# A change to a kernel

A Trainium2 kernel in raw Bass. Each change is traced through the code before it is run; then its result is given, and at the end why.

## The inputs

From the reference program:

~~~python
kernel_name = 'mk_adj_preln_d2_adj_r2_984c3d'
~~~

The reference program's inputs, by name, type and shape:

~~~text
x: float32 [32, 256, 128]
adj: float32 [256, 256]
L0_gnn_W1: float32 [256, 128]
L0_gnn_b1: float32 [256]
L0_gnn_g1: float32 [256]
L0_gnn_be1: float32 [256]
L0_gnn_W2: float32 [128, 256]
L0_gnn_b2: float32 [128]
L0_gnn_g2: float32 [128]
L0_gnn_be2: float32 [128]
L1_gnn_Wg0: float32 [128, 128]
L1_gnn_bg0: float32 [128]
L1_gnn_Wg1: float32 [128, 128]
L1_gnn_bg1: float32 [128]
L1_gnn_Wih: float32 [4, 512, 128]
L1_gnn_Whh: float32 [4, 512, 128]
L1_gnn_bih: float32 [4, 512]
L1_gnn_bhh: float32 [4, 512]
~~~

## The kernel

This version passes the check below. Parts that the changes do not touch are left out, as marked.

~~~python
import concourse.bass as bass
from concourse import mybir
from contextlib import ExitStack
F32 = mybir.dt.float32
F32R = mybir.dt.float32r
ALU = mybir.AluOpType
ACT = mybir.ActivationFunctionType
AX = mybir.AxisListType
P = 128
KIB = 1024
def gnn_lstm_kernel(nc, x, adj, W1, b1, g1, be1, W2, b2, g2, be2,
                    Wg0, bg0, Wg1, bg1, Wih, Whh, bih, bhh, out):
    B, N, D = x.shape
    TT = N // P
    HH = W1.shape[0] // P
    GB = 4
    NG = B // GB
    GC = GB * N
    BANK = 512
    CHUNKS = NG // 2
    CB = 2 * GB
    SKIP = Wih.shape[0]
    GATES = Wih.shape[1] // P
    RG = TT * GB
    EPS = 1e-5
    R_B1, R_G1, R_BE1 = 0, HH, 2 * HH
    R_B2, R_G2, R_BE2 = 3 * HH, 3 * HH + 1, 3 * HH + 2
    R_BIH = 3 * HH + 3
    R_BHH = R_BIH + SKIP * GATES
    ROWS = R_BHH + SKIP * GATES
    ctx = ExitStack()
    with ctx:
        base = -(-nc.sbuf_base // 64) * 64
        def row_bytes(shape):
            n = 4
            for d in shape[1:]:
                n *= d
            return n
        def at(name, shape, dt, offset):
            return nc.alloc_sbuf_tensor_at(name, shape, dt, offset=base + offset)
        NMAT = 2 * SKIP - 1
        HALF = NG // 2
# ... lines 43 to 45 left out
        z1 = at("z1", [P, HH, NG, GC], F32, AT_Z)
        h_hi = at("h_hi", [P, NG, GC], F32R, AT_Z)
        h_lo = at("h_lo", [P, NG, GC], F32R, AT_Z + 32 * KIB)
        z2 = at("z2", [P, NG, GC], F32, AT_Z2)
        agg_hi = at("agg_hi", [P, 2, GC], F32R, AT_Z2)
# ... lines 51 to 67 left out
        cell = at("cell", [P, HALF, BANK], F32, AT_Z2 + 16 * KIB)
        h_sum = at("h_sum", [P, 2, GC], F32, AT_Z2 + 24 * KIB)
        wl_hi = at("wl_hi", [P, NMAT, GATES, P], F32R, AT_WL)
        wl_lo = at("wl_lo", [P, NMAT, GATES, P], F32R, AT_WL + NMAT * 2 * KIB)
# ... lines 72 to 83 left out
        raw_1 = at("raw_1", [P, HH, D], F32, AT_Z + 52 * KIB)
        ahat_t = at("ahat_t", [P, TT, N], F32, AT_Z + 54 * KIB)
        lnst1 = at("lnst1", [P, CHUNKS, 2 * RG, 6], F32, AT_Z + 60 * KIB)
        lnt1 = at("lnt1", [P, CHUNKS, 6, 2 * RG], F32, AT_Z + 62 * KIB)
        raw_l = at("raw_l", [P, NMAT, GATES, D], F32, AT_R)
        small = {"at": AT_SMALL}
        def sb(name, shape, dt=F32):
            t = at(name, shape, dt, small["at"])
            small["at"] += -(-row_bytes(shape) // 32) * 32
            return t
        ident = sb("ident", [P, P])
        ident_r = sb("ident_r", [P, P], F32R)
        adj_hi = sb("adj_hi", [P, TT, N], F32R)
        adj_lo = sb("adj_lo", [P, TT, N], F32R)
        wg_hi = sb("wg_hi", [P, 2, P], F32R)
        wg_lo = sb("wg_lo", [P, 2, P], F32R)
        bg_r = sb("bg_r", [P, 2, P], F32R)
        rs_rows = sb("rs_rows", [P, N], F32R)
        vec = sb("vec", [P, ROWS])
        lbias = sb("lbias", [P, SKIP * GATES])
        mv = sb("mv", [P, 3, 2])
        sc_a = sb("sc_a", [P, 3])
        sh_a = sb("sh_a", [P, 3])
        deg = sb("deg", [P, 5, TT])
        bnt = sb("bnt", [P, 4, HH])
        powers = sb("powers", [P, 2 * RG])
        lnst = sb("lnst", [P, 2, RG, 6])
        lnt = sb("lnt", [P, 2, 6, RG])
        rstd1 = sb("rstd1", [P, CHUNKS, 2 * RG])
        shift1 = sb("shift1", [P, CHUNKS, 2 * RG])
        rstd = sb("rstd", [P, 2, RG])
        shift = sb("shift", [P, 2, RG])
        ps = ctx.enter_context(nc.psum_tensor("ps", [P, 8, BANK], F32))
        def both(first):
            return ps[:, first:first + 2, :].rearrange("p a c -> p (a c)")
        def sem(name):
            return ctx.enter_context(nc.semaphore(name))
        ld_adj, ld_w1, ld_w, ld_vec, ld_bg, ld_lstm = (sem(n) for n in ("ld_adj", "ld_w1", "ld_w", "ld_vec", "ld_bg", "ld_lstm"))
        LOADS = [(0, GB), (GB, GB)] + [(c * CB, CB) for c in range(1, CHUNKS)]
        ld_x = [sem(f"ld_x{n}") for n in range(len(LOADS))]
        x_landed = sem("x_landed")
        const_ready = sem("const_ready")
        setup_ps = sem("setup_ps")
        setup_sb = sem("setup_sb")
        rs_ps = sem("rs_ps")
        rs_read = sem("rs_read")
        ident_ready = sem("ident_ready")
        wl_ps, wl_head, wl_done = sem("wl_ps"), sem("wl_head"), sem("wl_done")
        step = sem("step")
        pstep = sem("pstep")
        var_ready, root_ready = sem("var_ready"), sem("root_ready")
        st_ready, stat_ready = sem("st_ready"), sem("stat_ready")
        n_act = sem("n_act")
        agg_ps, agg_head, agg_tail = (sem(n) for n in ("agg_ps", "agg_head", "agg_tail"))
        z1_ps, z1_sb = sem("z1_ps"), sem("z1_sb")
        bn1_ready, bn2_ready = sem("bn1_ready"), sem("bn2_ready")
        hid_ready, z2_ps, z2_sb = sem("hid_ready"), sem("z2_ps"), sem("z2_sb")
        y_ready, y_ps, x1_ready = sem("y_ready"), sem("y_ps"), sem("x1_ready")
        n_ready, n_head, n_tail = sem("n_ready"), sem("n_head"), sem("n_tail")
        agg2_ps, agg2_head, agg2_tail = (sem(n) for n in ("agg2_ps", "agg2_head", "agg2_tail"))
        r_ps, r_head, r_tail = sem("r_ps"), sem("r_head"), sem("r_tail")
        u_ps, u_head, u_tail = sem("u_ps"), sem("u_head"), sem("u_tail")
        h_ps, h_head, h_tail = sem("h_ps"), sem("h_head"), sem("h_tail")
        gates_ps = sem("gates_ps")
        ig_ready, f_ready, o_ready = sem("ig_ready"), sem("f_ready"), sem("o_ready")
        c_ready, tc_ready, h_done = sem("c_ready"), sem("tc_ready"), sem("h_done")
        sum_ready, last_sum_ready = sem("sum_ready"), sem("last_sum_ready")
        out_ps, row_ready = sem("out_ps"), sem("row_ready")
        out_done = sem("out_done")
        def act_tiles(g):
            return RG // 2 if g < 2 else RG // 4
        LN_ROWS = [(first // CB, slice(first % CB // GB * RG, (first % CB + graphs) // GB * RG)) for first, graphs in LOADS]
        STEPS = []
        for w in range(1, SKIP + 1):
            count = N // w
            parts = -(-count * GB // BANK)
            for s in range(w):
                for c in range(parts):
                    STEPS.append((w, s, c * (count // parts), count // parts))
        LAST = len(STEPS) - 1
        BEHIND = (0, 0, 0, 0)
        TURN = (0, 1, 2, 3)
        ROWS_AFTER, ROWS_APART = 5, 2
        ORDER, due, units = [], [], 0
        rounds = (NG // HALF) * len(STEPS)
        for r in range(rounds + max(BEHIND)):
            for q in TURN:
                if 0 <= r - BEHIND[q] < rounds:
                    turn, n = divmod(r - BEHIND[q], len(STEPS))
                    ORDER.append((turn * HALF + q, n))
                    units += 1
                    if due and due[0][1] <= units:
                        ORDER.append((due.pop(0)[0], None))
                        due = [(g, max(at_unit, units + ROWS_APART)) for g, at_unit in due]
                    if n == LAST:
                        due.append((turn * HALF + q, units + ROWS_AFTER))
                        due.sort()
        AT_END = [g for g, _ in due]
        ORDER += [(g, None) for g in AT_END]
        assert [g for g, n in ORDER if n is None] == list(range(NG))
        UNIT = {}
        for g, n in ORDER:
            if n is not None:
                UNIT[g, n] = len(UNIT)
        def row_banks(g):
            if g in AT_END:
                first = 2 * (AT_END.index(g) % 4)
                return first, first + 1
            return 1, 5
        LAST_G = NG - 1
        SUMS = 2
        def slot_done(g, n):
            if n:
                return UNIT[g, n - 1] + 1
            return UNIT[g - HALF, LAST] + 1 if g >= HALF else 0
        def seq(t, g, w, s, first, count):
            v = t[:, g, :].rearrange("p (t b) -> p t b", b=GB)
            lo = first * w + s
            return v[:, lo:lo + (count - 1) * w + 1:w, :]
        block = ctx.enter_context(nc.Block())
        @block.sync
        def _(sp):
            def load_x(n):
                first, graphs = LOADS[n]
                for t in range(TT):
                    sp.dma_start(x_row[:, t, first:first + graphs, :],
                                 x[first:first + graphs, t * P:(t + 1) * P, :].rearrange("b p d -> p b d")
                                 ).then_inc(ld_x[n], 16)
            sp.dma_start(raw_a[:, :, :], adj.rearrange("(t p) m -> p t m", p=P)).then_inc(ld_adj, 16)
            load_x(0)
            load_x(1)
            sp.dma_start(raw_1[:, :, :], W1.rearrange("(k p) d -> p k d", p=P)).then_inc(ld_w1, 16)
            for n in range(2, len(LOADS)):
                load_x(n)
            for n in range(len(LOADS)):
                sp.wait_ge(ld_x[n], 16 * TT)
                sp.sem_inc(x_landed, 1)
            sp.dma_start(raw_2[:, :], W2).then_inc(ld_w, 16)
            sp.dma_start(raw_g[:, 0, :], Wg0).then_inc(ld_w, 16)
            sp.dma_start(raw_g[:, 1, :], Wg1).then_inc(ld_w, 16)
            for w in range(SKIP):
                sp.dma_start(raw_l[:, w, :, :], Wih[w].rearrange("(q p) d -> p q d", p=P)).then_inc(ld_lstm, 16)
            for w in range(1, SKIP):
                sp.dma_start(raw_l[:, SKIP + w - 1, :, :], Whh[w].rearrange("(q p) d -> p q d", p=P)).then_inc(ld_lstm, 16)
            sp.wait_ge(const_ready, 5)
            for q in (0, 32, 64):
                for layer, v in ((0, bg0), (1, bg1)):
                    sp.dma_start(raw_bg[q:q + 1, layer, :], v.rearrange("(k p) -> k p", p=P)).then_inc(ld_bg, 16)
            with sp.Fori(0, NG) as g:
                for t in range(TT):
                    sp.wait_ge(row_ready, g * TT + (t + 1))
                    sp.dma_start(out[bass.ds(g * GB, GB), t * P:(t + 1) * P, :].rearrange("b p d -> p b d"),
                                 x_row[:, t, bass.ds(g * GB, GB), :]).then_inc(out_done, 16)
            sp.wait_ge(out_done, 16 * TT * NG)
        @block.gpsimd
        def _(pool):
            pool.memset(ident[:, :], 0.0).then_inc(const_ready, 1)
            pool.wait_ge(const_ready, 1)
            pool.affine_select(out=ident[:, :], in_=ident[:, :], compare_op=ALU.not_equal, fill=1.0,
                               base=0, pattern=[[-1, P]], channel_multiplier=1).then_inc(const_ready, 1)
            pool.memset(raw_bg[:, :, :], 0.0).then_inc(const_ready, 1)
            pool.memset(ones[:, :], 1.0).then_inc(const_ready, 1)
            pool.memset(rs_rows[:, :].bitcast(F32), 0.0).then_inc(const_ready, 1)
            pool.memset(powers[:, :], -0.5).then_inc(const_ready, 1)
            pool.wait_ge(const_ready, 6)
            links = {"value": 0}
            def link(instruction):
                links["value"] = links["value"] + 1
                instruction.then_inc(pstep, 1)
                pool.wait_ge(pstep, links["value"])
            def root(n, dst, v):
                pool.wait_ge(var_ready, n + 1)
                pool.tensor_tensor(dst, v, powers[:, 0:v.shape[-1]], ALU.pow).then_inc(root_ready, 1)
            def layernorm_stats(n, stats, temps, rstd_, shift_):
                even, odd = stats[:, :, 1], stats[:, :, 4]
                mean2, diff, both_, sq, v4, less_mean2 = temps
                half_r = both_
                pool.wait_ge(st_ready, n + 1)
                pool.tensor_tensor(mean2, even, odd, ALU.add)
                pool.tensor_tensor(diff, even, odd, ALU.subtract)
                link(pool.tensor_tensor(both_, stats[:, :, 2], stats[:, :, 5], ALU.add))
                pool.tensor_tensor(sq, diff, diff, ALU.mult)
                pool.tensor_scalar(less_mean2, mean2, -1.0, None, ALU.mult)
                link(pool.tensor_scalar(v4, both_, 4.0 / D, 4.0 * EPS, ALU.mult, ALU.add))
                link(pool.tensor_tensor(v4, v4, sq, ALU.add))
                link(pool.tensor_tensor(half_r, v4, powers[:, 0:v4.shape[-1]], ALU.pow))
                pool.tensor_tensor(shift_, less_mean2, half_r, ALU.mult)
                pool.tensor_scalar(rstd_, half_r, 2.0, None, ALU.mult).then_inc(stat_ready, 1)
                pool.wait_ge(stat_ready, n + 1)
            def normalise(dst, n, g, rstd_, shift_):
                k = g % 2
                if g >= 2:
                    pool.wait_ge(n_head, n - 1)
                    pool.wait_ge(n_tail, n - 1)
                for m in range(RG - act_tiles(g)):
                    t, b = divmod(m, GB)
                    last = pool.tensor_scalar(dst[:, k, t, b, :], x_row[:, t, g * GB + b, :],
                                              rstd_[:, m:m + 1], shift_[:, m:m + 1], ALU.mult, ALU.add)
                last.then_inc(n_ready, 1)
            root(0, deg[:, 4, :], deg[:, 3, :])
            for n, (first, graphs) in enumerate(LOADS):
                c, rows = LN_ROWS[n]
                layernorm_stats(n, lnst1[:, c, rows, :], [lnt1[:, c, t, rows] for t in range(6)],
                                rstd1[:, c, rows], shift1[:, c, rows])
                for g in range(first // GB, (first + graphs) // GB):
                    rows = slice(g % 2 * RG, (g % 2 + 1) * RG)
                    normalise(normed, g, g, rstd1[:, c, rows], shift1[:, c, rows])
            root(1, bnt[:, 1, 0:HH], bnt[:, 0, 0:HH])
            root(2, bnt[:, 1, 0:1], bnt[:, 0, 0:1])
            for g in range(NG):
                k = g % 2
                layernorm_stats(len(LOADS) + g, lnst[:, k, :, :], [lnt[:, k, t, :] for t in range(6)], rstd[:, k, :], shift[:, k, :])
                normalise(normed2, NG + g, g, rstd[:, k, :], shift[:, k, :])
            for g in range(LAST_G):
                pool.wait_ge(h_done, UNIT[g, LAST] + 1)
                if g >= SUMS:
                    pool.wait_ge(out_ps, g - SUMS + 1)
                pool.tensor_tensor(h_sum[:, g % SUMS, :], h_hi[:, g, :].bitcast(F32), h_lo[:, g, :].bitcast(F32),
                                   ALU.add).then_inc(sum_ready, 1)
        @block.tensor
        def _(pe):
            def three(dst, w_hi, w_lo, m_hi, m_lo, start, stop):
                pe.matmul(dst, w_hi, m_hi, start=start, stop=False, skip_group_check=True)
                pe.matmul(dst, w_hi, m_lo, start=False, stop=False, skip_group_check=True)
                return pe.matmul(dst, w_lo, m_hi, start=False, stop=stop, skip_group_check=True)
            def aggregate(k, a_hi, a_lo, done):
                for b in range(GB):
                    for m in range(TT):
                        rows = slice((m * GB + b) * D, (m * GB + b + 1) * D)
                        last = three(ps[:, 2 * k + b // 2, (b % 2) * N:(b % 2 + 1) * N], s_hi[:, k, rows], s_lo[:, k, rows],
                                     a_hi[:, m, :], a_lo[:, m, :], m == 0 and b % 2 == 0, m == TT - 1)
                last.then_inc(done, 1)
            pe.wait_ge(const_ready, 5)
            pe.wait_ge(ld_adj, 16)
            for m in range(TT):
                for n in range(TT):
                    last = pe.transpose(ps[:, 0, m * N + n * P:m * N + (n + 1) * P],
                                        raw_a[:, n, m * P:(m + 1) * P], ident[:, :])
            last.then_inc(setup_ps, 1)
            pe.wait_ge(ld_w1, 16)
            for k in range(HH):
                last = pe.transpose(ps[:, 1, k * P:(k + 1) * P], raw_1[:, k, :], ident[:, :])
            last.then_inc(setup_ps, 1)
            pe.wait_ge(setup_sb, 2)
            for m in range(TT):
                for n in range(TT):
                    last = pe.transpose(ps[:, 4, m * N + n * P:m * N + (n + 1) * P],
                                        a_norm[:, n, m * P:(m + 1) * P], ident[:, :])
            last.then_inc(setup_ps, 1)
            pe.wait_ge(setup_sb, 3)
            with pe.Fori(0, CHUNKS) as i:
                for k in range(2):
                    pe.wait_ge(n_tail, 2 * i + k + 1)
                    pe.wait_ge(agg_tail, 2 * i + k + 1)
                    aggregate(k, ahat_hi, ahat_lo, agg_ps)
                for k in range(2):
                    pe.wait_ge(agg_tail, 2 + 2 * i + k + 1)
                    for hh in range(HH):
                        pe.wait_ge(z1_sb, 2 * (2 * i + k) + hh + 1)
                        for c in range(2):
                            cols = slice(c * BANK, (c + 1) * BANK)
                            last = three(ps[:, 4 + 2 * hh + c, :], w1_hi[:, hh, :], w1_lo[:, hh, :],
                                         agg_hi[:, k, cols], agg_lo[:, k, cols], True, True)
                        last.then_inc(z1_ps, 1)
            pe.wait_ge(ld_vec, 16 * 8)
            pe.wait_ge(z1_sb, 2 + 2 * NG)
            pe.transpose(ps[:, 5, 0:ROWS], raw_v[:, :], ident[0:ROWS, 0:ROWS]).then_inc(setup_ps, 1)
            pe.wait_ge(ld_w, 48)
            for k in range(HH):
                last = pe.transpose(ps[:, 6, k * P:(k + 1) * P], raw_2[:, k * P:(k + 1) * P], ident[:, :])
            last.then_inc(setup_ps, 1)
            for m in range(TT):
                last = pe.matmul(ps[:, 7, 0:N], ones[:, :], adj_t[:, m, :], start=m == 0, stop=m == TT - 1)
            last.then_inc(rs_ps, 1)
            def transpose_lstm(first, count):
                for n in range(first, first + count):
                    for q in range(GATES):
                        last = pe.transpose(ps[:, n % 4, q * P:(q + 1) * P], raw_l[:, n, q, :], ident[:, :])
                    last.then_inc(wl_ps, 1)
            pe.wait_ge(ld_lstm, 16 * NMAT)
            transpose_lstm(0, 4)
            pe.wait_ge(setup_sb, 4)
            pe.wait_ge(rs_read, 1)
            with pe.Fori(0, CHUNKS) as i:
                for k in range(2):
# ... lines 369 to 378 left out
            def rows_again(k, bank):
                for t in range(TT):
                    for b in range(GB):
                        last = pe.transpose(ps[:, bank + t, b * D:(b + 1) * D],
                                            y_col[:, k, b * N + t * P:b * N + (t + 1) * P], ident[:, :])
                last.then_inc(y_ps, 1)
# ... lines 385 to 390 left out
            def graph_layers(i, rows_too):
                def rows_ahead(k):
                    if rows_too:
                        pe.wait_ge(y_ready, 2 * i + 4 + k + 1)
                        pe.wait_ge(h_tail, 2 * i + k + 1)
                        rows_again(k, 4 + 2 * k)
                for k in range(2):
                    pe.wait_ge(n_tail, NG + 2 * i + k + 1)
                    aggregate(k, adj_hi, adj_lo, agg2_ps)
                    if k == 0:
                        rows_ahead(0)
                for k in range(2):
                    pe.wait_ge(agg2_tail, 2 * i + k + 1)
                    for c in range(2):
                        dst = ps[:, 2 * k + c, :]
                        for n in range(2):
                            pe.matmul(dst[:, n * N:(n + 1) * N], bg_r[:, 0, :], rs_rows[:, :], start=n == 0, stop=False,
                                      skip_group_check=True)
                        cols = slice(c * BANK, (c + 1) * BANK)
                        last = three(dst, wg_hi[:, 0, :], wg_lo[:, 0, :], s_hi[:, k, cols], s_lo[:, k, cols], False, True)
                    last.then_inc(r_ps, 1)
                    if k == 0:
                        rows_ahead(1)
                for k in range(2):
                    pe.wait_ge(r_tail, 2 * i + k + 1)
                    if rows_too:
                        pe.wait_ge(x1_ready, 2 * i + 4 + k + 1)
                    else:
                        pe.wait_ge(h_tail, 2 * i + k + 1)
                    for n in range(GB * TT):
                        cols = slice(n * P, (n + 1) * P)
                        dst = ps[:, 4 + 2 * k + n // 4, (n % 4) * P:(n % 4 + 1) * P]
                        pe.matmul(dst, r_hi[:, k, cols], wg_hi[:, 1, :], start=True, stop=False, skip_group_check=True)
                        pe.matmul(dst, r_hi[:, k, cols], wg_lo[:, 1, :], start=False, stop=False, skip_group_check=True)
                        last = pe.matmul(dst, r_lo[:, k, cols], wg_hi[:, 1, :], start=False, stop=True, skip_group_check=True)
                    last.then_inc(u_ps, 1)
                for k in range(2):
                    pe.wait_ge(u_tail, 2 * i + k + 1)
                    for c in range(2):
                        for n in range(2):
                            pe.matmul(ps[:, 4 + 2 * k + c, n * N:(n + 1) * N], bg_r[:, 1, :], rs_rows[:, :],
                                      start=n == 0, stop=False, skip_group_check=True)
                    for b in range(GB):
                        for m in range(TT):
                            cols = slice(b * N + m * P, b * N + (m + 1) * P)
                            last = three(ps[:, 4 + 2 * k + b // 2, (b % 2) * N:(b % 2 + 1) * N],
                                         s_hi[:, k, cols], s_lo[:, k, cols],
                                         adj_hi[:, m, :], adj_lo[:, m, :], False, m == TT - 1)
                    last.then_inc(h_ps, 1)
            with pe.Fori(0, CHUNKS - 2) as i:
                graph_layers(i, True)
            for i in range(CHUNKS - 2, CHUNKS):
                graph_layers(i, False)
            def unit(k, g, n):
                w, s, first, count = STEPS[n]
                cols, q = count * GB, g % HALF
                x_hi, x_lo = (seq(t, g, w, s, first, count) for t in (h_hi, h_lo))
                gates = (0, 2, 1, 3) if s else (0, 2, 3)
                if s == 0 and w > 1:
                    pe.wait_ge(h_done, slot_done(g, n))
                for f in gates:
                    last = three(ps[:, 4 * k + f, 0:cols], wl_hi[:, w - 1, f, :], wl_lo[:, w - 1, f, :],
                                 x_hi, x_lo, True, s == 0)
                if s:
                    pe.wait_ge(h_done, slot_done(g, n))
                    m_hi, m_lo = mid_hi[:, q, 0:cols], mid_lo[:, q, 0:cols]
                    for f in gates:
                        last = three(ps[:, 4 * k + f, 0:cols], wl_hi[:, SKIP + w - 2, f, :],
                                     wl_lo[:, SKIP + w - 2, f, :], m_hi, m_lo, False, True)
                last.then_inc(gates_ps, 1)
            def rows_out(g):
                if g == LAST_G:
                    pe.wait_ge(last_sum_ready, 1)
                else:
                    pe.wait_ge(sum_ready, g + 1)
                v = h_sum[:, g % SUMS, :].rearrange("p (t b) -> p b t", b=GB)
                for t in range(TT):
                    for b in range(GB):
                        last = pe.transpose(ps[:, row_banks(g)[t], b * D:(b + 1) * D], v[:, b, t * P:(t + 1) * P], ident[:, :])
                last.then_inc(out_ps, 1)
            held = {}
            for g, n in ORDER:
                if n is None:
                    banks_ = row_banks(g)
                else:
                    k = UNIT[g, n] % 2
                    banks_ = [4 * k + f for f in ((0, 1, 2, 3) if STEPS[n][1] else (0, 2, 3))]
                units_read = max((held[bank][0] for bank in banks_ if bank in held), default=0)
                rows_read = max((held[bank][1] for bank in banks_ if bank in held), default=0)
                if units_read:
                    pe.wait_ge(o_ready, units_read)
                if rows_read:
                    pe.wait_ge(row_ready, TT * rows_read)
                if n is None:
                    rows_out(g)
                else:
                    if UNIT[g, n] < 2:
                        pe.wait_ge(h_tail, 2 + (NG if UNIT[g, n] else 1))
                    unit(k, g, n)
                for bank in banks_:
                    unit_, rows_ = held.get(bank, (0, 0))
                    held[bank] = (unit_, g + 1) if n is None else (UNIT[g, n] + 1, rows_)
        @block.scalar
        def _(act):
            act.sem_inc(z1_sb, 2)
            for row, v in ((R_B1, b1), (R_G1, g1), (R_BE1, be1)):
                act.dma_start(raw_v[row:row + HH, :], v.rearrange("(k p) -> k p", p=P)).then_inc(ld_vec, 16)
            for row, v in ((R_B2, b2), (R_G2, g2), (R_BE2, be2)):
                act.dma_start(raw_v[row:row + 1, :], v.rearrange("(k p) -> k p", p=P)).then_inc(ld_vec, 16)
            for row, v in ((R_BIH, bih), (R_BHH, bhh)):
                act.dma_start(raw_v[row:row + SKIP * GATES, :], v.rearrange("w (q p) -> (w q) p", p=P)).then_inc(ld_vec, 16)
            def normalise(dst, n, i, k, rstd_, shift_, tiles):
                for m in range(RG - tiles, RG):
                    t, b = divmod(m, GB)
                    last = act.activation(dst[:, k, t, b, :], x_row[:, t, i * CB + (k * GB + b), :], ACT.Identity,
                                          bias=shift_[:, m:m + 1], scale=rstd_[:, m:m + 1])
                last.then_inc(n_act, 1)
                act.wait_ge(n_act, n + 1)
            def normalise_1(i, k, tiles):
                n = 2 * i + k
                rows = slice(k * RG, (k + 1) * RG)
                normalise(normed, n, i, k, rstd1[:, i, rows], shift1[:, i, rows], tiles)
            def normalise_2(i, k, tiles):
                n = 2 * i + k
                act.wait_ge(stat_ready, len(LOADS) + n + 1)
                normalise(normed2, NG + n, i, k, rstd[:, k, :], shift[:, k, :], tiles)
            def rows_head(src, n, k):
                act.wait_ge(n_ready, n + 1)
                act.activation(s_hi[:, k, :], src[:, k, :, :, :].rearrange("p t b d -> p (t b d)"),
                               ACT.Relu).then_inc(n_head, 1)
            for k in range(2):
                act.wait_ge(stat_ready, k + 1)
                normalise_1(0, k, act_tiles(k))
                rows_head(normed, k, k)
            def first_half(i, more):
                def hidden(k, hh):
                    act.wait_ge(z1_ps, 2 * (2 * i + k) + hh + 1)
                    act.activation(z1[:, hh, 2 * i + k, :], both(4 + 2 * hh), ACT.Copy).then_inc(z1_sb, 1)
                def next_tiles(k):
                    act.wait_ge(stat_ready, i + 3)
                    act.wait_ge(n_tail, 2 * i + k + 1)
                    normalise_1(i + 1, k, act_tiles(2))
# ... lines 533 to 549 left out
            def lstm_head(n, bank):
                act.wait_ge(wl_ps, n + 1)
                act.activation(wl_hi[:, n, :, :].rearrange("p q c -> p (q c)"), bank, ACT.Copy).then_inc(wl_head, 1)
# ... lines 553 to 563 left out
            def batchnormed(i, k):
                if i:
                    act.wait_ge(y_ps, 2 * i + k - 1)
                act.activation(y_col[:, k, :], z2[:, 2 * i + k, :], ACT.Identity,
                               bias=sh_a[:, 2:3], scale=sc_a[:, 2:3]).then_inc(y_ready, 1)
            def graph_layers(i, more, batch_too):
# ... lines 570 to 580 left out
                for k in range(2):
# ... lines 582 to 586 left out
                    if more:
                        rows_head(normed2, NG + 2 * i + 2 + k, k)
                    act.activation(h_hi[:, 2 * i + k, :].rearrange("p (t b) -> p t b", b=GB),
                                   both(4 + 2 * k).rearrange("p (b t) -> p t b", b=GB), ACT.Relu).then_inc(h_head, 1)
            for i in range(2):
# ... lines 592 to 600 left out
            def tanh_c(u, q, cols):
                act.wait_ge(c_ready, u + 1)
                act.activation(gate[:, q, 2, 0:cols], cell[:, q, 0:cols], ACT.Tanh).then_inc(tc_ready, 1)
            before = None
            for g, n in ORDER:
                if n is None:
                    continue
                w, s, first, count = STEPS[n]
                cols, q, u = count * GB, g % HALF, UNIT[g, n]
                if before and slot_done(g, n) == u:
                    tanh_c(*before)
                    before = None
                for f in (0, 2, 1, 3) if s else (0, 2, 3):
                    if f == 0:
                        act.wait_ge(gates_ps, u + 1)
                        if slot_done(g, n):
                            act.wait_ge(h_done, slot_done(g, n))
                    col = (w - 1) * GATES + f
                    last = act.activation(gate[:, q, f, 0:cols], ps[:, 4 * (u % 2) + f, 0:cols],
                                          ACT.Tanh if f == 2 else ACT.Sigmoid, bias=lbias[:, col:col + 1])
                    if f == 2:
                        last.then_inc(ig_ready, 1)
                        if before:
                            tanh_c(*before)
                    elif f == 1:
                        last.then_inc(f_ready, 1)
                last.then_inc(o_ready, 1)
                before = (u, q, cols)
            tanh_c(*before)
        @block.vector
        def _(dve):
# ... lines 632 to 634 left out
            def link(instruction):
                links["value"] = links["value"] + 1
                instruction.then_inc(step, 1)
                dve.wait_ge(step, links["value"])
            def split(head, tail, src):
                link(dve.tensor_copy(head, src))
                return dve.tensor_tensor(tail, src, head.bitcast(F32), ALU.subtract)
            def rows_tail(src, n, k):
                dve.wait_ge(n_head, n + 1)
                dve.scalar_tensor_tensor(out=s_lo[:, k, :], in0=src[:, k, :, :, :].rearrange("p t b d -> p (t b d)"),
                                         scalar=0.0, in1=s_hi[:, k, :].bitcast(F32), op0=ALU.max,
                                         op1=ALU.subtract).then_inc(n_tail, 1)
            def row_stats(i, k):
                for t in range(TT):
                    for b in range(GB):
                        last = dve.bn_stats(lnst[:, k, t * GB + b, :], x_row[:, t, i * CB + (k * GB + b), :])
                last.then_inc(st_ready, 1)
            def batchnorm_affine(n, stats, first, width, rows, done):
# ... lines 653 to 657 left out
                scale, shift_ = sc_a[:, first:first + width], sh_a[:, first:first + width]
                dve.tensor_scalar(v, var, EPS, None, ALU.add).then_inc(var_ready, 1)
                if n == 1:
                    dve.wait_ge(setup_ps, 4)
                    link(dve.tensor_copy(vec[:, :], ps[:, 5, 0:ROWS]))
                bias, gamma, beta = (vec[:, r:r + width] for r in rows)
                link(dve.tensor_tensor(mu, mean, bias, ALU.add))
                link(dve.tensor_tensor(d, bias, mu, ALU.subtract))
                dve.wait_ge(root_ready, n + 1)
                link(dve.tensor_tensor(scale, root, gamma, ALU.mult))
                link(dve.tensor_tensor(d, d, scale, ALU.mult))
                dve.tensor_tensor(shift_, d, beta, ALU.add).then_inc(done, 1)
            row, col, diag, total, dinv = (deg[:, k, :] for k in range(5))
            dve.wait_ge(const_ready, 5)
# ... lines 672 to 682 left out
            link(dve.reduce_sum(col, adj_t[:, :, :], axis=AX.X))
            link(dve.scalar_tensor_tensor(out=total, in0=row, scalar=1.0, in1=col, op0=ALU.add, op1=ALU.add))
            dve.tensor_tensor(total, total, diag, ALU.subtract).then_inc(var_ready, 1)
            link(dve.tensor_copy(a_norm[:, :, :], raw_a[:, :, :]))
            for t in range(TT):
                block_ = slice(t * P, (t + 1) * P)
                last = dve.tensor_tensor(a_norm[:, t, block_], a_norm[:, t, block_], ident[:, :], ALU.add)
            link(last)
            dve.wait_ge(root_ready, 1)
# ... lines 692 to 694 left out
            def load_stats(n, c, first, graphs):
                dve.wait_ge(x_landed, n)
                for b in range(first, first + graphs):
                    for t in range(TT):
                        m = (b // GB * TT + t) * GB + b % GB
                        last = dve.bn_stats(lnst1[:, c, m, :], x_row[:, t, c * CB + b, :])
                return last
# ... lines 702 to 715 left out
                def hidden_stats(k, hh):
                    dve.wait_ge(z1_sb, 2 + 2 * (2 * i + k) + hh + 1)
                    for c in range(2):
                        dve.bn_stats(st1[:, hh, 2 * (2 * i + k) + c, :],
                                     z1[:, hh, 2 * i + k, c * BANK:(c + 1) * BANK]).then_inc(step, 1)
# ... lines 721 to 751 left out
            dve.tensor_copy(bg_r[64:65, :, :], bg_l[64:65, :, :].bitcast(F32))
            dve.tensor_tensor(lbias[:, :], vec[:, R_BIH:R_BIH + SKIP * GATES], vec[:, R_BHH:R_BHH + SKIP * GATES], ALU.add)
            dve.tensor_copy(ident_r[:, :], ident[:, :])
            split(adj_hi[:, :, :], adj_lo[:, :, :], adj_t[:, :, :])
            dve.wait_ge(ld_w, 48)
            split(wg_hi[:, :, :], wg_lo[:, :, :], raw_g[:, :, :])
            def lstm_tail(n, bank):
                dve.wait_ge(wl_head, n + 1)
                dve.tensor_tensor(wl_lo[:, n, :, :].rearrange("p q c -> p (q c)"), bank,
                                  wl_hi[:, n, :, :].rearrange("p q c -> p (q c)").bitcast(F32),
                                  ALU.subtract).then_inc(wl_done, 1)
# ... lines 763 to 777 left out
            def add_rows(i, k, bank):
                dve.wait_ge(y_ps, 2 * i + k + 1)
                g4 = x_row[:, :, bass.ds(i * CB + k * GB, GB), :]
                dve.tensor_tensor(g4, ps[:, bank:bank + 2, :].rearrange("p t (b d) -> p t b d", b=GB), g4,
                                  ALU.add).then_inc(x1_ready, 1)
            def graph_layers(i, more, rows_too):
                for k in range(2):
                    dve.wait_ge(agg2_head, 2 * i + k + 1)
                    dve.tensor_tensor(s_lo[:, k, :], both(2 * k), s_hi[:, k, :].bitcast(F32),
                                      ALU.subtract).then_inc(agg2_tail, 1)
                    if more and k == 0:
                        row_stats(i + 1, 0)
                if rows_too:
                    add_rows(i + 2, 0, 4)
                for k in range(2):
                    dve.wait_ge(r_head, 2 * i + k + 1)
                    dve.scalar_tensor_tensor(out=r_lo[:, k, :], in0=both(2 * k), scalar=0.0,
                                             in1=r_hi[:, k, :].bitcast(F32), op0=ALU.max,
                                             op1=ALU.subtract).then_inc(r_tail, 1)
                    if rows_too and k == 0:
                        add_rows(i + 2, 1, 6)
                if more:
                    row_stats(i + 1, 1)
                for k in range(2):
                    dve.wait_ge(u_head, 2 * i + k + 1)
                    dve.tensor_tensor(s_lo[:, k, :], both(4 + 2 * k), s_hi[:, k, :].bitcast(F32),
                                      ALU.subtract).then_inc(u_tail, 1)
                for k in range(2):
                    if more:
                        rows_tail(normed2, NG + 2 * i + 2 + k, k)
                    dve.wait_ge(h_head, 2 * i + k + 1)
                    head = h_hi[:, 2 * i + k, :].rearrange("p (t b) -> p t b", b=GB)
                    dve.scalar_tensor_tensor(out=h_lo[:, 2 * i + k, :].rearrange("p (t b) -> p t b", b=GB),
                                             in0=both(4 + 2 * k).rearrange("p (b t) -> p t b", b=GB), scalar=0.0,
                                             in1=head.bitcast(F32), op0=ALU.max, op1=ALU.subtract).then_inc(h_tail, 1)
            for k in range(2):
                add_rows(0, k, 4 + 2 * k)
                dve.wait_ge(x1_ready, k + 1)
                row_stats(0, k)
            for k in range(2):
                add_rows(1, k, 2 * k)
            dve.wait_ge(x1_ready, 4)
            for k in range(2):
                rows_tail(normed2, NG + k, k)
            with dve.Fori(0, CHUNKS - 2) as i:
                graph_layers(i, True, True)
            graph_layers(CHUNKS - 2, True, False)
            graph_layers(CHUNKS - 1, False, False)
            def count(instruction):
                links["value"] = links["value"] + 1
                instruction.then_inc(step, 1)
                return links["value"]
            def h_product(g, n):
                o_, tc_ = (gate[:, g % HALF, f, 0:STEPS[n][3] * GB] for f in (3, 2))
                dve.wait_ge(tc_ready, UNIT[g, n] + 1)
                return count(dve.tensor_tensor(o_, o_, tc_, ALU.mult))
            def h_parts(g, n):
                w, s, first, windows = STEPS[n]
                q = g % HALF
                h_ = gate[:, q, 3, 0:windows * GB]
                if s < w - 1:
                    return mid_hi[:, q, 0:windows * GB], mid_lo[:, q, 0:windows * GB], h_
                hi, lo = (seq(t, g, w, s, first, windows) for t in (h_hi, h_lo))
                return hi, lo, h_.rearrange("p (t b) -> p t b", b=GB)
            def finish(g, n):
                h_there = h_product(g, n)
                hi, lo, h_ = h_parts(g, n)
                dve.wait_ge(step, h_there)
                head_there = count(dve.tensor_copy(hi, h_))
                dve.wait_ge(step, head_there)
                dve.tensor_tensor(lo, h_, hi.bitcast(F32), ALU.subtract).then_inc(h_done, 1)
            def add_result(g):
                dve.wait_ge(out_ps, g + 1)
                for t, bank in enumerate(row_banks(g)):
                    rows = x_row[:, t, g * GB:(g + 1) * GB, :]
                    dve.tensor_tensor(rows, ps[:, bank, :].rearrange("p (b d) -> p b d", b=GB), rows,
                                      ALU.add).then_inc(row_ready, 1)
            before = None
            forgets = 0
            for g, n in ORDER:
                if n is None:
                    if before and g in AT_END:
                        finish(*before)
                        before = None
                        dve.wait_ge(h_done, UNIT[LAST_G, LAST] + 1)
                        dve.wait_ge(out_ps, LAST_G - SUMS + 1)
                        dve.tensor_tensor(h_sum[:, LAST_G % SUMS, :], h_hi[:, LAST_G, :].bitcast(F32),
                                          h_lo[:, LAST_G, :].bitcast(F32), ALU.add).then_inc(last_sum_ready, 1)
                    add_result(g)
                    continue
                w, s, first, windows = STEPS[n]
                q, cols, u = g % HALF, windows * GB, UNIT[g, n]
                if before and slot_done(g, n) == u:
                    finish(*before)
                    before = None
                i_, f_, g_ = (gate[:, q, f, 0:cols] for f in range(3))
                c_ = cell[:, q, 0:cols]
                dve.wait_ge(ig_ready, u + 1)
                if s == 0:
                    dve.tensor_tensor(c_, i_, g_, ALU.mult).then_inc(c_ready, 1)
                else:
                    dve.tensor_tensor(i_, i_, g_, ALU.mult)
                if before:
                    h_there = h_product(*before)
                    hi, lo, h_ = h_parts(*before)
                if s:
                    forgets += 1
                    dve.wait_ge(f_ready, forgets)
                    kept_there = count(dve.tensor_tensor(f_, f_, c_, ALU.mult))
                if before:
                    dve.wait_ge(step, h_there)
                    head_there = count(dve.tensor_copy(hi, h_))
                if s:
                    dve.wait_ge(step, kept_there)
                    dve.tensor_tensor(c_, i_, f_, ALU.add).then_inc(c_ready, 1)
                if before:
                    dve.wait_ge(step, head_there)
                    dve.tensor_tensor(lo, h_, hi.bitcast(F32), ALU.subtract).then_inc(h_done, 1)
                before = (g, n)
            if before:
                finish(*before)
_INS = ['x', 'adj', 'L0_gnn_W1', 'L0_gnn_b1', 'L0_gnn_g1', 'L0_gnn_be1', 'L0_gnn_W2', 'L0_gnn_b2', 'L0_gnn_g2',
        'L0_gnn_be2', 'L1_gnn_Wg0', 'L1_gnn_bg0', 'L1_gnn_Wg1', 'L1_gnn_bg1', 'L1_gnn_Wih', 'L1_gnn_Whh',
        'L1_gnn_bih', 'L1_gnn_bhh']
def kernel(**inputs):
    import numpy as _np
    import concourse.bacc as _bacc
    from concourse import mybir as _mybir
    from concourse.bass_utils import run_bass_kernel_spmd as _run
    nc = _bacc.Bacc("TRN2", target_bir_lowering=False, num_devices=1)
    arrays, args = {}, []
    for name in _INS:
        a = _np.ascontiguousarray(inputs[name])
        arrays[f"in_{name}_dram"] = a
        args.append(nc.dram_tensor(f"in_{name}_dram", a.shape, _mybir.dt.from_np(a.dtype), kind="ExternalInput").ap())
    shape = arrays["in_x_dram"].shape
    args.append(nc.dram_tensor("out_0_dram", shape, _mybir.dt.from_np(_np.dtype("float32")), kind="ExternalOutput").ap())
    gnn_lstm_kernel(nc, *args)
    r = _run(nc, [arrays], core_ids=[0])
    return r.results[0]["out_0_dram"]
~~~

## The check

Each version is built for the chip and then run in the instruction-level simulator with its race detector on. The run must end, and the outputs must be finite and agree with the reference within bounds. A version can fail by a data race, a semaphore race, a deadlock, NaN or inf, wrong values, a read of memory that it has not written, or a refusal by the build. The simulator fills memory that was never written with NaN and refuses most reads of bytes that still belong to an earlier tile.

## Change 1, to the kernel above

~~~diff
--- before.py
+++ after.py
@@ -147,7 +147,7 @@
         gates_ps = sem("gates_ps")
         ig_ready, f_ready, o_ready = sem("ig_ready"), sem("f_ready"), sem("o_ready")
         c_ready, tc_ready, h_done = sem("c_ready"), sem("tc_ready"), sem("h_done")
-        sum_ready, last_sum_ready = sem("sum_ready"), sem("last_sum_ready")
+        sum_ready = sem("sum_ready")
         out_ps, row_ready = sem("out_ps"), sem("row_ready")
         out_done = sem("out_done")
         def act_tiles(g):
@@ -294,12 +294,6 @@
                 k = g % 2
                 layernorm_stats(len(LOADS) + g, lnst[:, k, :, :], [lnt[:, k, t, :] for t in range(6)], rstd[:, k, :], shift[:, k, :])
                 normalise(normed2, NG + g, g, rstd[:, k, :], shift[:, k, :])
-            for g in range(LAST_G):
-                pool.wait_ge(h_done, UNIT[g, LAST] + 1)
-                if g >= SUMS:
-                    pool.wait_ge(out_ps, g - SUMS + 1)
-                pool.tensor_tensor(h_sum[:, g % SUMS, :], h_hi[:, g, :].bitcast(F32), h_lo[:, g, :].bitcast(F32),
-                                   ALU.add).then_inc(sum_ready, 1)
         @block.tensor
         def _(pe):
             def three(dst, w_hi, w_lo, m_hi, m_lo, start, stop):
@@ -459,10 +453,7 @@
                                      wl_lo[:, SKIP + w - 2, f, :], m_hi, m_lo, False, True)
                 last.then_inc(gates_ps, 1)
             def rows_out(g):
-                if g == LAST_G:
-                    pe.wait_ge(last_sum_ready, 1)
-                else:
-                    pe.wait_ge(sum_ready, g + 1)
+                pe.wait_ge(sum_ready, g + 1)
                 v = h_sum[:, g % SUMS, :].rearrange("p (t b) -> p b t", b=GB)
                 for t in range(TT):
                     for b in range(GB):
@@ -846,6 +837,12 @@
                 head_there = count(dve.tensor_copy(hi, h_))
                 dve.wait_ge(step, head_there)
                 dve.tensor_tensor(lo, h_, hi.bitcast(F32), ALU.subtract).then_inc(h_done, 1)
+            def sum_parts(g):
+                dve.wait_ge(h_done, UNIT[g, LAST] + 1)
+                if g >= SUMS:
+                    dve.wait_ge(out_ps, g - SUMS + 1)
+                dve.tensor_tensor(h_sum[:, g % SUMS, :], h_hi[:, g, :].bitcast(F32), h_lo[:, g, :].bitcast(F32),
+                                  ALU.add).then_inc(sum_ready, 1)
             def add_result(g):
                 dve.wait_ge(out_ps, g + 1)
                 for t, bank in enumerate(row_banks(g)):
@@ -859,10 +856,7 @@
                     if before and g in AT_END:
                         finish(*before)
                         before = None
-                        dve.wait_ge(h_done, UNIT[LAST_G, LAST] + 1)
-                        dve.wait_ge(out_ps, LAST_G - SUMS + 1)
-                        dve.tensor_tensor(h_sum[:, LAST_G % SUMS, :], h_hi[:, LAST_G, :].bitcast(F32),
-                                          h_lo[:, LAST_G, :].bitcast(F32), ALU.add).then_inc(last_sum_ready, 1)
+                        sum_parts(LAST_G)
                     add_result(g)
                     continue
                 w, s, first, windows = STEPS[n]
@@ -893,6 +887,8 @@
                 if before:
                     dve.wait_ge(step, head_there)
                     dve.tensor_tensor(lo, h_, hi.bitcast(F32), ALU.subtract).then_inc(h_done, 1)
+                    if before[1] == LAST:
+                        sum_parts(before[0])
                 before = (g, n)
             if before:
                 finish(*before)
~~~

### Trace

1. The diff, hunk by hunk.
   - Semaphores: `last_sum_ready` is dropped and `sum_ready` stays.
   - gpsimd: the loop `for g in range(LAST_G)` is removed. With it go its waits on `h_done` and `out_ps`, its writes of `h_sum[:, g % SUMS, :]` and its increments of `sum_ready`.
   - tensor: `rows_out` now waits `sum_ready >= g + 1` for every g.
   - vector: a new `sum_parts(g)` waits on `h_done` and, for g >= 2, on `out_ps >= g - 1`. It then adds `h_hi` and `h_lo` into `h_sum` and increments `sum_ready`.
   - vector: the tail sum of the last group becomes `sum_parts(LAST_G)`.
   - vector: after each in-loop `h_done` increment, `if before[1] == LAST: sum_parts(before[0])`.

2. Sizes. `both` joins two 512-column banks and is copied to a row of GC columns, so GC = 1024, N = 256 and TT = 2. `TURN = (0, 1, 2, 3)` together with the assert that the row entries equal `range(NG)` gives HALF = 4 and NG = 8. Let L = len(STEPS). Then UNIT[g, n] = 4·(turn·L + n) + q with g = 4·turn + q. STEPS[0] and STEPS[1] are w = 1, s = 0. The last step has s = w − 1 and w > 1 (`transpose_lstm(0, 4)` needs NMAT >= 4), so s > 0 there.

3. ORDER around the turn change. Group 0 finishes at unit 4L−4 with units = 4L−3, so it is due at 4L+2. Its row entry therefore comes after unit 4L+1. After that pop group 1 is due at max(4L+3, 4L+4) = 4L+4, so its row entry comes after unit 4L+3. Groups 2 and 3 follow after 4L+5 and 4L+7. Groups 4 to 7 fall due only after 8L units, so AT_END = [4, 5, 6, 7]. The entries run: …, 4L−1, 4L, 4L+1, rows 0, 4L+2, 4L+3, rows 1, …

4. Is the new operand pattern legal and written? `h_sum`, `h_hi` and `h_lo` are SBUF tensors, and `dve.tensor_tensor` took the same three operands in the removed tail. The wait `h_done >= UNIT[g, LAST] + 1` covers the `lo` write just before it; the Trainium skill says in its Vector engine page that a same-engine read after write needs a semaphore, and this is that wait. `sum_ready` now has one incrementing engine with increments in g order, so the count g + 1 names group g. No fault here.

5. When does vector reach each sum? `slot_done(g, n)` is u − 3 for n > 0, and at the turn it is UNIT[g−4, LAST] + 1 = u − 3 as well. Past the very first unit, where `before` is still None, it is never u, so the early `finish` is not taken. The sum of group g runs while vector processes the unit after (g, LAST): sum 0 in unit 4L−3, sum 1 in 4L−2, sum 2 in 4L−1, sum 3 in 4L. Sums 0 and 1 carry no `out_ps` wait and close on `h_done`.

6. Does sum 2 hang? It waits `out_ps >= 1`, that is `rows_out(0)`. PE must first pass units 4L and 4L+1.
   - Unit 4L uses banks 0, 2, 3, last held by unit 4L−2: `o_ready >= 4L−1`.
   - Unit 4L+1 uses banks 4, 6, 7, last held by 4L−1: `o_ready >= 4L`.
   - Both are w = 1, s = 0, so `unit` has no `h_done` wait.
   - Scalar's unit 4L−1 needs `h_done >= 4L−4` and, for the tanh of 4L−2, `c_ready >= 4L−1`. Vector gave both before sum 2.
   - `rows_out(0)` uses banks 1 and 5: `o_ready >= 4L`, no earlier rows, `sum_ready >= 1`.
   All are met, so `out_ps` reaches 1 and sum 2 goes through, with vector held back until then.

7. Does sum 3 hang? In unit 4L vector waits `ig_ready`, issues `c_ready` 4L+1, waits `tc_ready` for unit 4L−1, and raises `h_done` to 4L. It then enters `sum_parts(3)` and stops at `dve.wait_ge(out_ps, 2)`. The second count of `out_ps` comes from `rows_out(1)`.

8. Path of PE to `rows_out(1)`. Unit 4L+2 waits `o_ready >= 4L+1`, and scalar's unit 4L can deliver it. Unit 4L+3 waits `o_ready >= 4L+2`; scalar's unit 4L+1 needs the tanh of unit 4L, for which `c_ready` 4L+1 exists. So PE arrives at the rows-1 entry. There `row_banks(1)` is (1, 5), the same pair as for group 0. After `rows_out(0)` the bookkeeping line `held[bank] = (unit_, g + 1) if n is None` left rows_ = 1 on banks 1 and 5. Units 4L+2 and 4L+3 use 0, 2, 3 and 4, 6, 7. Hence `rows_read` = 1 and PE executes `pe.wait_ge(row_ready, TT * rows_read)`, which is `row_ready >= 2`.

9. Who raises `row_ready`? Only `add_result`, on vector: `ALU.add).then_inc(row_ready, 1)`. `add_result(0)` sits at the rows-0 entry, after vector's unit 4L+1. Vector is still inside unit 4L, at the wait of step 7. So vector waits for `out_ps` 2 from PE, PE waits for `row_ready` 2 from vector, and vector's instruction that raises it lies later in its own stream. The wait blocks its queue, so the cycle cannot open.

10. Did the base avoid this? There the `out_ps` wait sat on gpsimd, whose stall did not hold back `add_result`. Vector could run units 4L and 4L+1, wait for `out_ps` 1 and free banks 1 and 5. Moving the wait into the vector stream at unit 4L joins the two orders.

11. Remaining places. Sum 6, in vector's unit 8L−1, would need `rows_out(4)` on banks 0 and 1, whose prior rows entry on bank 1 is group 3; that row is added well earlier, so this place is open. The tail `sum_parts(7)` keeps its old position and waits. Reuse of `h_sum` slots is guarded by `out_ps`, so no data race was found.

12. Weighing. The only fault found is the cycle of steps 7 to 9. It depends on counts and program order, not on timing, so it occurs on every schedule, before any output rows of group 0 are stored. The partly left-out parts (`batchnorm_affine`, `first_half`, `graph_layers`) lie earlier and are not changed by the diff. The forecast is a hang: vector at `out_ps >= 2`, PE at `row_ready >= 2`.

Verdict before the run: it deadlocks (chance of passing: 3 in 100).

### Result

The version deadlocked.

~~~text
DeadlockException: Deadlock detected!
simulate(): machine quiescent with 19 timeline(s) still parked — deadlock:
  core 0 I-2303: parked on SemWait { wait: SyncWait { sync_type: semaphore, id: 165, ant_name: Some("row_ready"), wait_mode: sem_ge_imm, wait_value: Some(2), wait_reg: None }, receive_overhead_ns: 12 }
  core 0 I-3934: parked on SemWait { wait: SyncWait { sync_type: semaphore, id: 160, ant_name: Some("c_ready"), wait_mode: sem_ge_imm, wait_value: Some(46), wait_reg: None }, receive_overhead_ns: 8 }
  core 0 I-5460: parked on SemWait { wait: SyncWait { sync_type: semaphore, id: 164, ant_name: Some("out_ps"), wait_mode: sem_ge_imm, wait_value: Some(2), wait_reg: None }, receive_overhead_ns: 7 }
[cut]
~~~

## Trying a fix

Steps 7 to 9 found this cycle: `row_ready` 2 is the PE wait before `rows_out(1)`, `out_ps` 2 is vector in `sum_parts(3)`, and `c_ready` 46 is scalar behind vector, with 4L = 44. The list is cut. A repair must put the third and fourth sums after the row additions that release them.

~~~diff
--- before.py
+++ after.py
@@ -857,5 +857,5 @@
                         finish(*before)
                         before = None
-                        sum_parts(LAST_G)
+                    sum_parts(g)
                     add_result(g)
                     continue
@@ -888,6 +888,4 @@
                     dve.wait_ge(step, head_there)
                     dve.tensor_tensor(lo, h_, hi.bitcast(F32), ALU.subtract).then_inc(h_done, 1)
-                    if before[1] == LAST:
-                        sum_parts(before[0])
                 before = (g, n)
             if before:
~~~

Each sum now runs on vector at its own row entry, just before `add_result(g)`. The earlier `add_result` calls have already seen the `out_ps` count it needs and raised `row_ready`. Its `h_done` count was raised some units before, or by `finish` at the end. PE meets the same entries in the same order, so neither queue needs a later instruction of the other. No memory is added; the remaining risk is a race or order fault that the hang hid, which seems small. Chance of passing: 93 in 100.

The patched version passed the check.

The run confirms that the patch cures the hang; the patched version was not run on a chip. It adds more order than needed: each sum waits for its row entry, giving up the overlap of sum and transposes with vector's preceding units. The cause's "must put the third and fourth sums after the row additions" is too strong: by step 6 the third went through, and more `h_sum` slots, space permitting, could also break the cycle.

## Why change 1 failed

The deciding rule comes from the code: a wait must not stand in its own stream before the instruction that it depends on, directly or through another engine. Before the change the `out_ps` wait for these sums sat on gpsimd, where a stall did not hold back `add_result`. A chip would hang on the same counts; not run there.

The trace in hindsight. Steps 7 to 9 decided it, and they hold. The recount gives the rows-0 entry after unit 4L+1 and rows 1 after 4L+3, as step 3 states. Step 6's finding that sum 2 goes through also holds, since the parked wait on `out_ps` is for the second count. Step 11 named no second fault, and the patched version showed none; its open path for sum 6 in unit 8L−1 was not run, since the patched version sums group 6 at its row entry. Step 12's remark about left-out parts did not carry the finding.

To carry over. When a producer that waits for a buffer slot moves onto the engine that also frees the consumer's banks, follow the consumer's own bank wait and check that its increment does not lie later in that same engine's stream.
